# A change to a kernel

A Trainium2 kernel in raw Bass. Each change is traced through the code before it is run; then its result is given, and at the end why.

## The kernel

This version passes the check below. Parts that the changes do not touch are left out, as marked.

~~~python
from contextlib import ExitStack
import numpy as np
import concourse.bass as bass
from concourse import mybir
F32 = mybir.dt.float32
F32R = mybir.dt.float32r
BF16 = mybir.dt.bfloat16
ALU = mybir.AluOpType
ACT = mybir.ActivationFunctionType
AX = mybir.AxisListType
P = 128
NF4 = np.array([-1.0, -0.6961928009986877, -0.5250730514526367, -0.39491748809814453,
                -0.28444138169288635, -0.18477343022823334, -0.09105003625154495, 0.0,
                0.07958029955625534, 0.16093020141124725, 0.24611230194568634,
                0.33791524171829224, 0.44070982933044434, 0.5626170039176941,
                0.7229568362236023, 1.0], dtype=np.float32)
BOUNDS = (NF4[:-1] + NF4[1:]) * np.float32(0.5)
LEVELS = len(BOUNDS)
QBLOCK = 64
EPS = 1e-5
TINY = 1.2e-38
STEEP = float(2.0 ** 64)
def level_bound(i):
    b = BOUNDS[i]
    return float(b if NF4[i + 1] > 0 else np.nextafter(b, np.float32(2.0), dtype=np.float32))
def layer_kernel(nc, x, wq, bq, wk, bk, wv, bv, w1, w2, w3, out):
    B, S, E = x.shape
    T = B * S
    KC = E // P
    H, D = 32, 16
    HID = w1.shape[0]
    NJ = -(-HID // P)
    HLAST = HID - (NJ - 1) * P
    Q4 = 4
    BK, TB = 512, 256
    NBK, NHB = T // BK, T // TB
    TI, GI = TB // Q4, 16
    NG = TI // GI
    GG = NHB * NG
    DV = D + 1
    MV = Q4 * DV
    Q_TERMS = (0, 1, 2, 0, 1, 0)
    K_TERMS = (0, 0, 0, 1, 1, 2)
    TS = TB + 16
    GROUPS = [range(0, 4), range(4, 8), range(8, 10), range(10, NJ)]
    NJG = 4
    ORDER = [(g, b if g % 2 == 0 else NBK - 1 - b) for g in range(len(GROUPS)) for b in range(NBK)]
    NBL = len(ORDER)
    LAST_G = NBL - NBK
    STEPS = [(n, j) for n in range(NBL) for j in GROUPS[ORDER[n][0]]]
    NS = len(STEPS)
    LAST_STEP = [max(s for s in range(NS) if STEPS[s][0] == n) for n in range(NBL)]
    FIRST_STEP = [min(s for s in range(NS) if STEPS[s][0] == n) for n in range(NBL)]
    FIRST_OF = [FIRST_STEP[NBK * g] for g in range(len(GROUPS))]
    LOADS = [n for n in range(NBL) if n < NBK or ORDER[n][1] not in (ORDER[n - 1][1], ORDER[n - 2][1], ORDER[n - 3][1])]
    DRAIN_AT = {}
# ... lines 57 to 59 left out
    def rows_of(j):
        return HLAST if j == NJ - 1 else P
    UNITS = []
    for g, js in enumerate(GROUPS):
        UNITS += [("w", g, j) for j in js] + [("t", g, t) for t in range(2)]
    NU = len(UNITS)
    NU0 = len(GROUPS[0]) + 2
    def turns_of(u):
        kind, g, _ = UNITS[u]
        return [("f", u, s) for s in range(2 if kind == "w" else -(-len(GROUPS[g]) // 2))]
    def valid(g):
        return min(HID, P * (GROUPS[g][-1] + 1)) - P * GROUPS[g][0]
    def even_width(g):
        return -(-valid(g) // QBLOCK) * QBLOCK
    def odd_width(g):
        return -(-(valid(g) + QBLOCK // 2) // QBLOCK) * QBLOCK
    def width(u):
        kind, g, _ = UNITS[u]
        return 2 * E if kind == "w" else even_width(g) + odd_width(g)
    def parts_of(u):
        kind, _, j = UNITS[u]
        return rows_of(j) if kind == "w" else P
    WMAX = max(width(u) for u in range(NU))
    NBMAX = WMAX // QBLOCK
    NY = 3
    NQK, NV, NPV = 5, 4, 4
    xf = x.rearrange("b s e -> (b s) e")
    of = out.rearrange("b s e -> (b s) e")
    w3_pairs = w3.rearrange("(r two) h -> r (two h)", two=2)
    qk_d = nc.dram_tensor("qk_parts", [2, NHB, 3 * E, TS], BF16, kind="Internal").ap()
    v_d = nc.dram_tensor("v_blocks", [NHB, E, TB], F32, kind="Internal").ap()
    dq_d = nc.dram_tensor("dequantised", [NU, P, WMAX], F32, kind="Internal").ap()
    x1_d = nc.dram_tensor("x1_parts", [NBK, P, 2, KC, BK], F32, kind="Internal").ap()
    FIRST_LOAD = 3 * KC * (NBK - 1) + 3
    LV_P = [1, 1, 1, 1, 1, 1, 1, 1, 2, 2, 2, 2] * NBK
    LV_A = [2] * GG
    for b in range(NBK - 1):
        LV_A[8 * b + 10:8 * b + 13] = [1, 1, 1]
    LV_F = [(1, 2)] * 4 + [(2, 2)] + [(1, 2)] * 2 + [(2, 3)] * 8 + [(2, 2)] * (FIRST_OF[2] - 15) + [(3, 3)] * 6
    LV_F += [(0, 0)] * (NS - len(LV_F))
    TURNS = [("w", 0, c) for c in range(KC)] + [("x", 0, c) for c in range(KC)]
    P_TURNS = {}
    for b in range(NBK):
        if b == 0:
            for c in range(KC):
                P_TURNS.setdefault(c, []).append(("w", 1, c))
                P_TURNS.setdefault(KC + c, []).append(("w", 2, c))
        if b + 1 < NBK:
            for c in range(KC):
                P_TURNS.setdefault(3 * KC * b + 2 * KC - 1 + c, []).append(("x", b + 1, c))
    for tau in range(3 * KC * NBK):
        TURNS += P_TURNS.get(tau, [])
    NPT = len(TURNS)
    HEADS = [range(0, 7), range(7, 14), range(14, 21), range(21, 28), range(28, 32)]
    CT_AT, XT_AT, MOMENTS_AT, NORM_AT, F_AT = {}, {}, {}, {}, {}
# ... lines 115 to 121 left out
    LATE = {8 * b + 8 + k: 8 * b + 13 for b in range(NBK - 1) for k in range(2)}
    CONTEXT_AT = {}
    for G in range(GG):
        CONTEXT_AT.setdefault(max(G + 3, LATE.get(G, 0)), []).append(G)
    for G in range(GG):
        TURNS += CT_AT.get(G, []) + XT_AT.get(G, [])
    T_UNITS = [u for u in range(NU0) if UNITS[u][0] == "t"]
    W_UNITS = [u for u in range(NU0) if UNITS[u][0] == "w"]
    TAIL_1 = [("f", u, s) for u in T_UNITS for s in range(2)]
    TAIL_2 = [("f", u, s) for u in W_UNITS[:2] for s in range(2)]
    TURNS += TAIL_1 + TAIL_2
    CT_LAST = [("ct", NBK - 1, k) for k in range(len(HEADS))]
    XT_LAST = [("xt", NBK - 1, c) for c in range(KC)]
    F_TURNS = {0: [("f", W_UNITS[2], 0), ("f", W_UNITS[2], 1), CT_LAST[0]],
               1: [("f", W_UNITS[3], 0), ("f", W_UNITS[3], 1), CT_LAST[1]],
               2: CT_LAST[2:4], 3: CT_LAST[4:], 5: XT_LAST[:2], 6: XT_LAST[2:]}
    MOMENTS_F, NORM_F = 3, 4
    done = 0
    finished = []
    for at, n in enumerate(LV_P + LV_A + [sum(p) for p in LV_F]):
        done += n
        while len(finished) < NU and done >= LEVELS * (len(finished) + 1):
            finished.append(at - len(LV_P) - len(LV_A))
    assert len(finished) == NU and finished[NU0 - 1] < -4
    RELOAD_AT = {}
    at = 7
    for u in range(NU0, NU):
        kind, g, _ = UNITS[u]
        back = finished[u] + 1
        if g == 1:
            back = max(back, 8 if kind == "t" else 4)
        else:
            back = max(back, FIRST_OF[g - 1] + 1)
        at = max(at, back + 1)
        if len(F_TURNS.get(at, [])) >= 2:
            at += 1
        F_TURNS.setdefault(at, []).extend(turns_of(u))
        RELOAD_AT.setdefault(back, []).append(u)
        assert at <= FIRST_OF[g] + (kind == "t"), (u, UNITS[u], at)
    for s in range(NS):
        TURNS += F_TURNS.get(s, [])
    TURN = {key: n for n, key in enumerate(TURNS)}
    HIGH = {key: n for n, key in enumerate(k for k in TURNS if k[0] != "ct")}
    with ExitStack() as both, ExitStack() as proj, ExitStack() as att:
        def sb(name, shape, dt, stack=both):
            return stack.enter_context(nc.sbuf_tensor(name, shape, dt))
        def sem(name):
            return both.enter_context(nc.semaphore(name))
        def bank(name, n):
            return both.enter_context(nc.psum_tensor(name, [P, n, 512], F32))
# ... lines 172 to 187 left out
        nf_acc = sb("nf_acc", [P, 2, WMAX], F32)
# ... lines 189 to 199 left out
        st_0 = [sb(n, [P, H, TS], BF16, att) for n in ("q_st0", "k_st0")]
        v_bd_0 = sb("v_bd_0", [P, MV, TI], F32, att)
        st_1 = [sb(n, [P, H, TS], BF16, att) for n in ("q_st1", "k_st1")]
        stacks = (st_0, st_1)
# ... lines 204 to 209 left out
        v_bd = (v_bd_0, v_bd_1)
# ... lines 211 to 220 left out
        f3_lb = sb("f3_lb", [P, NJG, E], F32R)
        f3_hb = sb("f3_hb", [P, NJG, E], F32R)
        f1_a, f3_a, f1_b, f3_b = (f1_ha, f1_la), (f3_ha, f3_la), (f1_hb, f1_lb), (f3_hb, f3_lb)
        f1, f3 = (f1_a, f1_b), (f3_a, f3_b)
        ps_t = bank("ps_t", 2)
        ps_s = bank("ps_s", 2)
        ps_p = bank("ps_p", 4)
        s_ident = sem("s_ident")
        s_const = sem("s_const")
        s_vzero = sem("s_vzero")
        s_szero = sem("s_szero")
        s_pad = sem("s_pad")
        s_x = [sem(f"s_xin{b}") for b in range(NBK)]
        s_w = [sem(f"s_win{i}") for i in range(3)]
        s_bias = sem("s_bias")
        s_tr = sem("s_tr")
        s_th = sem("s_th")
        s_tl = sem("s_tl")
        s_proj = sem("s_proj")
        s_qh = sem("s_qh")
        s_qr = sem("s_qr")
# ... lines 242 to 264 left out
        s_stx = [sem(f"s_stx{i}") for i in range(2)]
        s_nld = [sem(f"s_nld{i}") for i in range(2)]
        s_nmax = sem("s_nmax")
        s_nden = sem("s_nden")
        s_nrec = sem("s_nrec")
        s_nnorm = sem("s_nnorm")
        s_ny = sem("s_ny")
        s_nacc = sem("s_nacc")
        s_dq = sem("s_dq")
        s_dst = sem("s_dst")
        s_rld = [sem(f"s_rld{u}") for u in range(NU)]
        s_ldx = [sem(f"s_ldx{i}") for i in range(2)]
        s_gate = sem("s_gate")
        s_up = sem("s_up")
        s_silu = sem("s_silu")
        s_hid = sem("s_hid")
        s_hh = sem("s_hh")
        s_hl = sem("s_hl")
        s_down = sem("s_down")
# ... lines 284 to 291 left out
        s_out = sem("s_out")
        def wait(eng, s, value):
            if value > 0:
                eng.wait_ge(s, value)
        def of_slot(n, slot, slots):
            return (n - slot + slots - 1) // slots
        def parts_stored(eng, tiles):
            for r in range(NQK):
                wait(eng, s_stq[r], 32 * of_slot(tiles, r, NQK))
        def values_stored(eng, tiles):
            for r in range(NV):
                wait(eng, s_stv[r], 16 * of_slot(tiles, r, NV))
        def x1_stored(eng, b):
            for r in range(2):
                eng.wait_ge(s_stx[r], 16 * 2 * (b + 1))
        def psum_free(eng, tau):
            b, k = divmod(tau, 3 * KC)
            if k < 2 * KC:
                eng.wait_ge(s_qr, 2 * KC * b + k + 1)
            else:
                eng.wait_ge(s_vev, KC * b + k - 2 * KC + 1)
        def down_over(eng, step):
            n = STEPS[step][0]
            if step == LAST_STEP[n]:
                eng.wait_ge(s_sum, Q4 * (n + 1))
            else:
                eng.wait_ge(s_down, step + 1 - n)
        def load_stacks(eng, hb):
            for b in range(3):
                for i, terms in enumerate((Q_TERMS, K_TERMS)):
                    for half in range(2):
                        part = terms[3 * half + b]
                        eng.dma_start(stacks[hb % 2][i][64 * half + b:64 * half + 64:4].rearrange("r h t -> r (h t)"),
                                      qk_d[i, hb, part * E:(part + 1) * E].rearrange("(r h) t -> r (h t)", h=H)
                                      ).then_inc((s_ldq, s_ldk)[i][hb % 2], 16)
        def load_w(eng, i, q):
            eng.dma_start(wst[32 * q:32 * q + 32, i % 2],
                          (wq, wk, wv)[i].rearrange("(h m q) e -> q h m e", m=KC, q=Q4)[q]).then_inc(s_w[i], 16)
        def load_x(eng, b, e):
            eng.dma_start(part[TI * e:TI * e + TI, cols(b)],
                          xf[BK * b + TB * e:BK * b + TB * e + TB, :].rearrange("(q i) f -> i q f", q=Q4)
                          ).then_inc(s_x[b], 16)
        def blocks(t):
            return t.rearrange("p (b k) -> p b k", k=QBLOCK)
        def turn_bank(key):
            n = TURN[key]
            if n < NPT:
                return (ps_t, ps_s)[n % 4 // 2][:, n % 2]
            return ps_t[:, n % 2]
# ... lines 341 to 356 left out
        def cols(b, e=None):
            return slice(Q4 * b, Q4 * b + Q4)
        block = both.enter_context(nc.Block())
        @block.sync
        def _(sp):
            loaded = [0]
            def load_unit():
                u = loaded[0]
                if u == NU:
                    return
                loaded[0] += 1
                kind, g, k = UNITS[u]
                wait(sp, s_ny, LEVELS * (u - 1))
                if kind == "w":
                    for w in range(2):
                        sp.dma_start(nf_w[0:parts_of(u), u % 2, E * w:E * w + E],
                                     (w1, w2)[w][P * k:P * k + parts_of(u), :]).then_inc(s_nld[u % 2], 16)
                else:
                    rows = w3_pairs[P * k:P * k + P]
                    first, n, odd = P * GROUPS[g][0], even_width(g), odd_width(g)
                    sp.dma_start(nf_w[:, u % 2, 0:n], rows[:, first:first + n]).then_inc(s_nld[u % 2], 16)
                    first += HID - QBLOCK // 2
                    sp.dma_start(nf_w[:, u % 2, n:n + odd], rows[:, first:first + odd]).then_inc(s_nld[u % 2], 16)
            def levels(n, state=[0]):
                state[0] += n
                while loaded[0] < NU and state[0] >= LEVELS * (loaded[0] - 1):
                    load_unit()
            def store_unit(u):
                sp.wait_ge(s_dq, u + 1)
                sp.dma_start(dq_d[u, 0:parts_of(u), 0:width(u)], nf_acc[0:parts_of(u), u % 2, 0:width(u)]).then_inc(s_dst, 16)
            stored = [0]
            def store_units(slot):
                while stored[0] < NU and finished[stored[0]] < slot:
                    store_unit(stored[0])
                    stored[0] += 1
            def reload(u):
                kind, g, k = UNITS[u]
                sp.wait_ge(s_dst, 16 * (u + 1))
                if g == 1 and kind == "t":
                    x1_stored(sp, NBK - 1)
                if g >= 2:
                    sp.wait_ge(s_sum, Q4 * NBK * (g - 1))
                if kind == "w":
                    at = P * (k - GROUPS[g][0])
                    for w in range(2):
                        sp.dma_start(f1[g % 2][1][0:parts_of(u), w, :, at:at + P].bitcast(F32),
                                     dq_d[u, 0:parts_of(u), E * w:E * w + E].rearrange("p (c k) -> p c k", c=KC)
                                     ).then_inc(s_rld[u], 16)
                else:
                    for r, first in enumerate((0, even_width(g) + QBLOCK // 2)):
                        home = f3[g % 2][1][:, :, TB * k + P * r:TB * k + P * r + P].bitcast(F32)
                        whole = valid(g) // P
                        if whole:
                            sp.dma_start(home[:, 0:whole], dq_d[u, :, first:first + P * whole].rearrange(
                                "p (j h) -> p j h", h=P)).then_inc(s_rld[u], 16)
                        if valid(g) % P:
                            sp.dma_start(home[:, whole, 0:valid(g) % P],
                                         dq_d[u, :, first + P * whole:first + valid(g)]).then_inc(s_rld[u], 16)
            def load_v(hb):
                for q in range(Q4):
                    sp.dma_start(v_bd[hb % 2][32 * q:32 * q + 32, DV * q:DV * q + D],
                                 v_d[hb].rearrange("(d t) s -> t d s", d=D)[:, :, TI * q:TI * q + TI]
                                 ).then_inc(s_ldv[hb % 2], 16)
            for q in range(2):
                load_w(sp, 0, q)
# ... lines 422 to 439 left out
            for tau in range(3 * KC * NBK + 1):
                b, k = divmod(tau - 1, 3 * KC)
                if tau and k < 2 * KC:
                    i, m = divmod(k, KC)
                    n = 2 * KC * b + k
                    sp.wait_ge(s_ql, n + 1)
                    for e in range(2):
                        sp.dma_start(qk_d[i, 2 * b + e].rearrange("(a f) t -> f a t", a=3)[P * m:P * m + P],
                                     qk_p[:, n % NQK, :, TB * e:TB * e + TS]).then_inc(s_stq[n % NQK], 16)
                elif tau:
                    m = k - 2 * KC
                    n = KC * b + m
                    sp.wait_ge(s_vev, n + 1)
                    sp.dma_start(v_d[2 * b:2 * b + 2, P * m:P * m + P].rearrange("e f t -> f e t"),
                                 v_t[:, n % NV].rearrange("p (e t) -> p e t", e=2)).then_inc(s_stv[n % NV], 16)
                store_units(tau - len(LV_P) - len(LV_A))
                if tau < len(LV_P):
                    levels(LV_P[tau])
                if tau == FIRST_LOAD:
                    parts_stored(sp, 2 * KC)
                    sp.wait_ge(s_szero, 2)
                    load_stacks(sp, 0)
                    values_stored(sp, KC)
                    sp.wait_ge(s_vzero, 1 + Q4)
                    load_v(0)
            sp.wait_ge(s_szero, 4)
            load_stacks(sp, 1)
            for G in range(GG):
                hb, g = divmod(G, NG)
                store_units(G - len(LV_A))
                levels(LV_A[G])
                if g == 1 and hb + 1 < NHB:
                    if hb:
                        sp.wait_ge(s_pv, NG * hb)
                    else:
                        sp.wait_ge(s_vzero, 2 + 2 * Q4)
                    values_stored(sp, KC * ((hb + 1) // 2 + 1))
                    load_v(hb + 1)
                if g == 3 and hb + 2 < NHB:
                    sp.wait_ge(s_score, NG * hb + NG)
                    parts_stored(sp, 2 * KC * ((hb + 2) // 2 + 1))
                    load_stacks(sp, hb + 2)
                if G == GG - NG:
                    sp.wait_ge(s_score, GG - NG)
                    for u in T_UNITS + W_UNITS:
                        reload(u)
                for key in XT_AT.get(G, []):
# ... lines 487 to 489 left out
            def load_x1(n):
                b = ORDER[n][1]
                if n < 2:
                    sp.wait_ge(s_score, GG)
                else:
                    sp.wait_ge(s_up, LAST_STEP[max(k for k in range(n) if ORDER[k][1] == (b + 2) % NBK)] + 1)
                x1_stored(sp, b)
                sp.dma_start(x1_hl[b % 2][:].bitcast(F32), x1_d[b]).then_inc(s_ldx[b % 2], 16)
            def store_out(n, q):
                b = ORDER[n][1]
                sp.wait_ge(s_o, Q4 * (n - LAST_G) + q + 1)
                for e in range(2):
                    t0 = BK * b + TB * e + TI * q
                    sp.dma_start(of[t0:t0 + TI, :], part[TI * e:TI * e + TI, Q4 * b + q]).then_inc(s_out, 16)
            load_x1(0)
            load_x1(1)
            for s in range(NS):
                n, j = STEPS[s]
                store_units(s)
                levels(sum(LV_F[s]))
                if s == 4:
                    sp.wait_ge(s_pv, GG)
                    sp.wait_ge(s_tr, TURN[CT_LAST[-1]] + 1)
                for u in RELOAD_AT.get(s, []):
                    reload(u)
                for key in F_TURNS.get(s, []):
                    if key[0] == "xt":
                        _, bb, c = key
                        sp.wait_ge(s_tl, TURN[key] + 1)
                        sp.dma_start(x1_d[bb, :, :, c], x1_st[:, c % 2].bitcast(F32)).then_inc(s_stx[c % 2], 16)
                for m in LOADS:
                    if m >= 2 and s == LAST_STEP[max(k for k in range(m) if ORDER[k][1] == (ORDER[m][1] + 2) % NBK)]:
                        load_x1(m)
                for m in DRAIN_AT.get(s, []):
# ... lines 524 to 531 left out
        def _(pool):
            pool.memset(qk_p[:, :, :, BK:], 0.0).then_inc(s_pad, 1)
            pool.memset(ident[:], 0.0).then_inc(s_ident, 1)
            pool.wait_ge(s_ident, 1)
            pool.affine_select(out=ident[:], in_=ident[:], compare_op=ALU.not_equal, fill=1.0, base=0,
                               pattern=[[-1, P]], channel_multiplier=1).then_inc(s_ident, 1)
            for i in range(LEVELS):
                pool.memset(bound_b[:, i:i + 1], -level_bound(i) * STEEP).then_inc(s_const, 1)
            pool.memset(half_neg[:], -0.5).then_inc(s_const, 1)
            pool.wait_ge(s_const, LEVELS + 1)
            level = [0]
            def normalise(u):
                p, w = parts_of(u), width(u)
                pool.wait_ge(s_nrec, u + 1)
                v = blocks(nf_w[0:p, u % 2, 0:w])
                pool.tensor_tensor(v, v, nf_rec[0:p, 0:w // QBLOCK].unsqueeze(2).to_broadcast(
                    [p, w // QBLOCK, QBLOCK]), ALU.mult).then_inc(s_nnorm, 1)
            def scale(u):
                p, w = parts_of(u), width(u)
                pool.wait_ge(s_nacc, LEVELS * (u + 1))
                acc = blocks(nf_acc[0:p, u % 2, 0:w])
                pool.tensor_tensor(acc, acc,
                                   nf_max[0:p, u % 2, 0:w // QBLOCK].unsqueeze(2).to_broadcast(
                                       [p, w // QBLOCK, QBLOCK]), ALU.mult).then_inc(s_dq, 1)
            def around(n):
                for at in range(level[0], min(level[0] + n, LEVELS * NU)):
                    u, i = divmod(at, LEVELS)
                    if i == 8 and u + 1 < NU:
                        normalise(u + 1)
                    if i == LEVELS - 1:
                        scale(u)
                level[0] = min(level[0] + n, LEVELS * NU)
            def clear(slot):
                if slot:
                    pool.wait_ge(s_vzero, 1 + Q4)
                    pool.wait_ge(s_ql, 2 * KC * NBK)
                    parts_stored(pool, 2 * KC * NBK)
                    values_stored(pool, KC * NBK)
                pool.memset(v_bd[slot][:], 0.0).then_inc(s_vzero, 1)
                pool.wait_ge(s_vzero, (1 + Q4) * slot + 1)
                for q in range(Q4):
                    pool.memset(v_bd[slot][32 * q:32 * q + 32, DV * q + D], 1.0).then_inc(s_vzero, 1)
                pool.wait_ge(s_vzero, (1 + Q4) * (slot + 1))
            def clear_stacks(slot):
                if slot:
                    pool.wait_ge(s_proj, 3 * KC * NBK)
                else:
                    pool.wait_ge(s_proj, 3 * KC * (NBK - 1))
                for st in stacks[slot]:
                    pool.memset(st[:].bitcast(F32), 0.0).then_inc(s_szero, 1)
            clear(0)
            normalise(0)
            for tau in range(3 * KC * NBK):
                if tau == 3 * KC * (NBK - 1):
                    clear_stacks(0)
                around(LV_P[tau])
            clear_stacks(1)
            clear(1)
            for G in range(GG):
                around(LV_A[G] // 2)
                if G in MOMENTS_AT:
                    b = MOMENTS_AT[G]
                    pool.wait_ge(s_ve, b + 1)
                    pool.tensor_tensor(rstd[:], ve[:], half_neg[:], ALU.pow).then_inc(s_rstd, 1)
                around(LV_A[G] - LV_A[G] // 2)
            for s in range(NS):
                around(LV_F[s][0])
                if s == MOMENTS_F:
                    pool.wait_ge(s_ve, NBK)
                    pool.tensor_tensor(rstd[:], ve[:], half_neg[:], ALU.pow).then_inc(s_rstd, 1)
                around(LV_F[s][1])
            for n in range(Q4 * NBK):
                q = n % Q4
                pool.wait_ge(s_ve2, n + 1)
                wait(pool, s_o, n - Q4 + 1)
                pool.tensor_tensor(rstd[:, q:q + 1], ve[:, q:q + 1], half_neg[:, 0:1], ALU.pow).then_inc(s_rstd2, 1)
        @block.scalar
        def _(act):
            level = [0]
            def steep(n):
                for at in range(level[0], min(level[0] + n, LEVELS * NU)):
                    u, i = divmod(at, LEVELS)
                    p, w = parts_of(u), width(u)
                    if i == 0:
                        act.wait_ge(s_nnorm, u + 1)
                    wait(act, s_nacc, at - NY + 1)
                    act.activation(nf_y[0:p, at % NY, 0:w], nf_w[0:p, u % 2, 0:w], ACT.Identity,
                                   bias=bound_b[0:p, i:i + 1], scale=STEEP).then_inc(s_ny, 1)
                level[0] = min(level[0] + n, LEVELS * NU)
            def high(key):
                act.wait_ge(s_tr, TURN[key] + 1)
                kind, k, c = key
                if kind == "w":
                    dst, src = w_hl[k][:, 0, c], turn_bank(key)
                elif kind == "x":
                    if k >= 2:
                        act.wait_ge(s_proj, 3 * KC * (k - 1))
                    dst, src = x_hl[k % 2][:, 0, c], turn_bank(key)
                elif kind == "xt":
                    wait(act, s_stx[c % 2], 16 * (2 * k + c // 2))
                    dst, src = x1_st[:, c % 2, 0], turn_bank(key)
                else:
                    src, dst = turn_shape(key)
                    dst = dst[0]
                    g = UNITS[k][1]
                    if g == 0:
                        act.wait_ge(s_score, GG)
                    elif g == 1:
                        x1_stored(act, NBK - 1)
                    else:
                        act.wait_ge(s_sum, Q4 * NBK * (g - 1))
                act.activation(dst, src, ACT.Copy).then_inc(s_th, 1)
            def part_high(n):
                b, k = divmod(n, 2 * KC)
                i, m = divmod(k, KC)
                tau = 3 * KC * b + k
                act.wait_ge(s_proj, tau + 1)
                wait(act, s_stq[n % NQK], 32 * (n // NQK))
                act.activation(qk_p[:, n % NQK, 0, 0:BK], ps_p[:, tau % 3], ACT.Identity,
                               bias=bias[:, i, m:m + 1]).then_inc(s_qh, 1)
            def part_middle(n):
                i = n % (2 * KC) // KC
                act.wait_ge(s_qr, n + 1)
                act.activation(qk_p[:, n % NQK, 1, 0:BK], qk_r[:, n % 3], ACT.Copy).then_inc(s_qm, 1)
            def value(n):
                b, m = divmod(n, KC)
                tau = 3 * KC * b + 2 * KC + m
                act.wait_ge(s_proj, tau + 1)
                wait(act, s_stv[n % NV], 16 * (n // NV))
                act.activation(v_t[:, n % NV], ps_p[:, tau % 3], ACT.Identity, bias=bias[:, 2, m:m + 1]
                               ).then_inc(s_vev, 1)
            def exp(G):
                act.wait_ge(s_ssub, G + 1)
                act.activation(prob[:, G % 2], prob[:, G % 2], ACT.Exp, scale=1.0 / float(np.sqrt(np.float32(D)))
                               ).then_inc(s_exp, 1)
            def context(G):
                hb, g = divmod(G, NG)
                b, e = divmod(hb, 2)
                act.wait_ge(s_pv, G + 1)
                if e == 0 and g == 0 and b:
                    act.wait_ge(s_tr, TURN[("ct", b - 1, len(HEADS) - 1)] + 1)
                at = TI * e + GI * g
                act.activation(ctx[:, :, at:at + GI],
                               ps_p[0:MV, (G + 3) % NPV].rearrange("p (i h) -> p h i", h=H), ACT.Copy
                               ).then_inc(s_ctx, 1)
            def norm_1(b):
                act.wait_ge(s_nmr, b + 1)
                for q in range(Q4):
                    t = part[:, Q4 * b + q]
                    act.activation(t, t, ACT.Identity, bias=nmr[:, q:q + 1], scale=rstd[:, q:q + 1]
                                   ).then_inc(s_x1, 1)
            def norm_2(n, q):
                act.wait_ge(s_nmr2, Q4 * (n - LAST_G) + q + 1)
                t = part[:, Q4 * ORDER[n][1] + q]
                act.activation(t, t, ACT.Identity, bias=nmr[:, q:q + 1], scale=rstd[:, q:q + 1]).then_inc(s_o, 1)
# ... lines 687 to 714 left out
            for G in range(GG):
                for at in CONTEXT_AT.get(G, []):
                    context(at)
                steep(LV_A[G] // 2)
                exp(G)
                for key in XT_AT.get(G, []):
                    high(key)
                if G in NORM_AT:
                    norm_1(NORM_AT[G])
                steep(LV_A[G] - LV_A[G] // 2)
            context(GG - 3)
            for key in TAIL_1:
                high(key)
            context(GG - 2)
            for key in TAIL_2:
                high(key)
            context(GG - 1)
            for s in range(NS):
                n, j = STEPS[s]
                rows = rows_of(j)
                act.wait_ge(s_gate, s + 1)
                wait(act, s_hl, s - 1)
                act.activation(silu[0:rows, s % 2], ps_s[0:rows, 0], ACT.Silu).then_inc(s_silu, 1)
                steep(LV_F[s][0])
                act.wait_ge(s_hid, s + 1)
                if s >= 2:
                    down_over(act, s - 2)
                act.activation(hid_hl[0:rows, s % 2, 0], silu[0:rows, s % 2], ACT.Copy).then_inc(s_hh, 1)
                for key in F_TURNS.get(s, []):
                    if key[0] != "ct":
                        high(key)
# ... lines 746 to 756 left out
        def _(pe):
            def three(dst, wh, wl, rh, rl, start, stop):
                pe.matmul(dst, wh, rh, start=start, stop=False)
                pe.matmul(dst, wh, rl, start=False, stop=False)
                return pe.matmul(dst, wl, rh, start=False, stop=stop)
            def turn(key):
                n = TURN[key]
                wait(pe, s_tl, n - 3 if n < NPT else n - 1)
                kind, k, c = key
                dst = turn_bank(key)
# ... lines 767 to 783 left out
                else:
                    u, s = k, c
                    kind, g, k = UNITS[u]
                    pe.wait_ge(s_rld[u], 64 if kind == "t" and valid(g) > P and valid(g) % P else 32)
                    if kind == "w":
                        rows, jj = rows_of(k), k - GROUPS[g][0]
# ... lines 790 to 799 left out
            def project(tau):
# ... lines 801 to 804 left out
                if k == 0:
                    pe.wait_ge(s_th, HIGH[("x", b, KC - 1)] + 1)
                    pe.wait_ge(s_tl, TURN[("x", b, KC - 1)] + 1)
                if b == 0 and m == 0:
                    pe.wait_ge(s_th, HIGH[("w", i, KC - 1)] + 1)
                    pe.wait_ge(s_tl, TURN[("w", i, KC - 1)] + 1)
                w, xx = w_hl[i], x_hl[b % 2]
                for c in range(KC):
                    t = three(ps_p[:, tau % 3], w[:, 0, c, m * P:(m + 1) * P], w[:, 1, c, m * P:(m + 1) * P],
                              xx[:, 0, c], xx[:, 1, c], c == 0, c == KC - 1)
                t.then_inc(s_proj, 1)
            def scores(G):
                hb, g = divmod(G, NG)
                if g == 0:
                    pe.wait_ge(s_ldq[hb % 2], 16 * 6 * (hb // 2 + 1))
                    pe.wait_ge(s_ldk[hb % 2], 16 * 6 * (hb // 2 + 1))
                wait(pe, s_ssub, G - 1)
                q_st, k_st = stacks[hb % 2]
                for i in range(GI):
                    for q in range(Q4):
                        s = q * TI + g * GI + i
                        t = pe.matmul(ps_s[32 * q:32 * q + 32, G % 2, i * H:(i + 1) * H],
                                      q_st[:, :, s], k_st[:, :, s], start=True, stop=True)
                t.then_inc(s_score, 1)
            def values(G):
                hb, g = divmod(G, NG)
                if G == 0:
                    pe.wait_ge(s_vev, KC * NBK)
                if g == 0:
                    pe.wait_ge(s_ldv[hb % 2], 16 * Q4 * (hb // 2 + 1))
                pe.wait_ge(s_probT, G + 1)
                wait(pe, s_ctx, G - NPV + 1)
                for i in range(GI):
                    t = pe.matmul(ps_p[0:MV, (G + 3) % NPV, i * H:(i + 1) * H], v_bd[hb % 2][:, :, g * GI + i],
                                  probT[:, G % 2, i], start=True, stop=True)
                t.then_inc(s_pv, 1)
            def gate_up(s):
# ... lines 842 to 844 left out
                if s == FIRST_STEP[n]:
                    pe.wait_ge(s_ldx[b % 2], 16 * sum(ORDER[m][1] % 2 == b % 2 for m in LOADS if m <= n))
                if n % NBK == 0:
                    last = ("f", UNITS.index(("w", g, j)), 1)
# ... lines 849 to 851 left out
                for w, s_done in enumerate((s_gate, s_up)):
                    if s == 0:
                        pe.wait_ge(s_ssub, GG)
                    wait(pe, (s_silu, s_hid)[w], s)
                    fh, fl = (t[:, w, :, jj * P:jj * P + rows] for t in f1[g % 2])
                    for c in range(KC):
# ... lines 858 to 860 left out
            def down(s):
# ... lines 862 to 873 left out
                for q in range(Q4):
                    if s == FIRST_STEP[n]:
                        wait(pe, s_drain, Q4 * (n - 1) + q + 1)
                    hh, hl = (hid_hl[0:rows, s % 2, a, q * P:(q + 1) * P] for a in range(2))
                    t = three(ps_p[:, q], hh, hl, fh, fl, s == FIRST_STEP[n], s == LAST_STEP[n])
# ... lines 879 to 915 left out
        def _(dve):
            level = [0]
            def biggest(u):
                p, w = parts_of(u), width(u)
                dve.wait_ge(s_nld[u % 2], 32 * (u // 2 + 1))
                wait(dve, s_dq, u - 1)
                dve.tensor_reduce(nf_max[0:p, u % 2, 0:w // QBLOCK], blocks(nf_w[0:p, u % 2, 0:w]), AX.X, ALU.max,
                                  apply_absolute_value=True).then_inc(s_nmax, 1)
            def denominator(u):
                p, nb = parts_of(u), width(u) // QBLOCK
                dve.wait_ge(s_nmax, u + 1)
                dve.tensor_scalar(nf_den[0:p, 0:nb], nf_max[0:p, u % 2, 0:nb], TINY, None, ALU.max
                                  ).then_inc(s_nden, 1)
            def reciprocal(u):
                p, nb = parts_of(u), width(u) // QBLOCK
                dve.wait_ge(s_nden, u + 1)
                dve.reciprocal(nf_rec[0:p, 0:nb], nf_den[0:p, 0:nb]).then_inc(s_nrec, 1)
            BEFORE = {6: biggest, 7: denominator, 8: reciprocal}
            def lift(n):
                for at in range(level[0], min(level[0] + n, LEVELS * NU)):
                    u, i = divmod(at, LEVELS)
                    p, w = parts_of(u), width(u)
                    acc, y = nf_acc[0:p, u % 2, 0:w], nf_y[0:p, at % NY, 0:w]
                    dve.wait_ge(s_ny, at + 1)
                    if i == 0:
                        wait(dve, s_dst, 16 * (u - 1))
                        dve.tensor_scalar(acc, y, float(NF4[1]), float(NF4[0]), ALU.min, ALU.max
                                          ).then_inc(s_nacc, 1)
                    else:
                        dve.wait_ge(s_nacc, at)
                        dve.scalar_tensor_tensor(out=acc, in0=y, scalar=float(NF4[i + 1]), in1=acc,
                                                 op0=ALU.min, op1=ALU.max).then_inc(s_nacc, 1)
                    if i in BEFORE and u + 1 < NU:
                        BEFORE[i](u + 1)
                level[0] = min(level[0] + n, LEVELS * NU)
            def low(key):
                dve.wait_ge(s_th, HIGH[key] + 1)
                kind, k, c = key
                src = turn_bank(key)
                if kind == "w":
                    hi, lo = w_hl[k][:, 0, c], w_hl[k][:, 1, c]
                elif kind == "x":
                    hi, lo = x_hl[k % 2][:, 0, c], x_hl[k % 2][:, 1, c]
                elif kind == "xt":
                    hi, lo = x1_st[:, c % 2, 0], x1_st[:, c % 2, 1]
                else:
                    src, (hi, lo) = turn_shape(key)
                dve.tensor_tensor(lo, src, hi.bitcast(F32), ALU.subtract).then_inc(s_tl, 1)
            def part_rest(n):
                b, k = divmod(n, 2 * KC)
                i, m = divmod(k, KC)
                dve.wait_ge(s_qh, n + 1)
                dve.scalar_tensor_tensor(out=qk_r[:, n % 3], in0=ps_p[:, (3 * KC * b + k) % 3],
                                         scalar=bias[:, i, m:m + 1], in1=qk_p[:, n % NQK, 0, 0:BK],
                                         op0=ALU.add, op1=ALU.subtract).then_inc(s_qr, 1)
            def part_low(n):
                i = n % (2 * KC) // KC
                dve.wait_ge(s_qm, n + 1)
                dve.tensor_tensor(qk_p[:, n % NQK, 2, 0:BK], qk_r[:, n % 3], qk_p[:, n % NQK, 1, 0:BK],
                                  ALU.subtract).then_inc(s_ql, 1)
            def scores_of(G):
                return ps_s[:, G % 2].rearrange("p (i t) -> p i t", t=H)
            def highest(G):
                dve.wait_ge(s_score, G + 1)
                dve.tensor_reduce(smax[:, G % 2], scores_of(G), AX.X, ALU.max).then_inc(s_smax, 1)
            def shift(G):
                dve.wait_ge(s_smax, G + 1)
                dve.tensor_tensor(prob[:, G % 2], scores_of(G), smax[:, G % 2].unsqueeze(2).to_broadcast([P, GI, H]),
                                  ALU.subtract).then_inc(s_ssub, 1)
            def swap(G):
                dve.wait_ge(s_exp, G + 1)
                wait(dve, s_pv, G - 1)
                dve.transpose(probT[:, G % 2].rearrange("p i h -> p (i h)"),
                              prob[:, G % 2].rearrange("p i h -> p (i h)")).then_inc(s_probT, 1)
# ... lines 990 to 1004 left out
            def moments(b):
                dve.wait_ge(s_y, len(HEADS) * (b + 1))
                for q in range(Q4):
                    dve.bn_stats(st6[:, q], part[:, Q4 * b + q]).then_inc(s_bn, 1)
                for q in range(Q4):
                    dve.wait_ge(s_bn, Q4 * b + q + 1)
                    dve.bn_aggr(mv[:, q], st6[:, q]).then_inc(s_mv, 1)
                dve.wait_ge(s_mv, Q4 * (b + 1))
                dve.tensor_scalar(ve[:], mv[:, :, 1], EPS, None, ALU.add).then_inc(s_ve, 1)
            def mean_shift(b):
                dve.wait_ge(s_rstd, b + 1)
                dve.scalar_tensor_tensor(out=nmr[:], in0=mv[:, :, 0], scalar=-1.0, in1=rstd[:],
                                         op0=ALU.mult, op1=ALU.mult).then_inc(s_nmr, 1)
# ... lines 1018 to 1037 left out
            for G in range(GG):
# ... lines 1039 to 1042 left out
                if G in NORM_AT:
                    mean_shift(NORM_AT[G])
                lift(LV_A[G] // 2)
                for key in CT_AT.get(G, []):
                    add_context(key)
                if G in MOMENTS_AT:
                    moments(MOMENTS_AT[G])
                for key in XT_AT.get(G, []):
                    low(key)
                lift(LV_A[G] - LV_A[G] // 2)
            swap(GG - 1)
            for key in TAIL_1 + TAIL_2:
                low(key)
            def drain(n):
                b = ORDER[n][1]
                for q in range(Q4):
                    dve.wait_ge(s_sum, Q4 * n + q + 1)
                    t = part[:, Q4 * b + q]
                    dve.tensor_tensor(t, ps_p[:, q], t, ALU.add).then_inc(s_drain, 1)
                    if n >= LAST_G:
                        a = Q4 * (n - LAST_G) + q + 1
                        dve.wait_ge(s_drain, Q4 * n + q + 1)
                        dve.bn_stats(st6[:, q], t).then_inc(s_bn2, 1)
                        if q:
                            shift_2(a - 1, q - 1)
                        dve.wait_ge(s_bn2, a)
                        dve.bn_aggr(mv[:, q], st6[:, q]).then_inc(s_mv2, 1)
                        dve.wait_ge(s_mv2, a)
                        dve.tensor_scalar(ve[:, q:q + 1], mv[:, q, 1:2], EPS, None, ALU.add).then_inc(s_ve2, 1)
                if n >= LAST_G:
                    shift_2(Q4 * (n - LAST_G) + Q4, Q4 - 1)
            def shift_2(a, q):
                dve.wait_ge(s_rstd2, a)
                dve.scalar_tensor_tensor(out=nmr[:, q:q + 1], in0=mv[:, q, 0:1], scalar=-1.0, in1=rstd[:, q:q + 1],
                                         op0=ALU.mult, op1=ALU.mult).then_inc(s_nmr2, 1)
# ... lines 1078 to 1102 left out
_INS = ["L0_attn_hidden_states", "L0_attn_wq", "L0_attn_bq", "L0_attn_wk", "L0_attn_bk", "L0_attn_wv",
        "L0_attn_bv", "L0_ffn_w1", "L0_ffn_w2", "L0_ffn_w3"]
def kernel(**inputs):
# ... lines 1106 to 1109 left out
    for name in _INS:
        a = np.ascontiguousarray(inputs[name])
        arrays[f"in_{name}"] = a
        args.append(nc.dram_tensor(f"in_{name}", a.shape, mybir.dt.from_np(a.dtype), kind="ExternalInput").ap())
    shape = inputs["L0_attn_hidden_states"].shape
    args.append(nc.dram_tensor("out_0", shape, F32, kind="ExternalOutput").ap())
# ... lines 1116 to 1119 left out
~~~

## The check

Each version is built for the chip and then run in the instruction-level simulator with its race detector on. The run must end, and the outputs must be finite and agree with the reference within bounds. A version can fail by a data race, a semaphore race, a deadlock, NaN or inf, wrong values, a read of memory that it has not written, or a refusal by the build. The simulator fills memory that was never written with NaN and refuses most reads of bytes that still belong to an earlier tile.

## Change 1, to the kernel above

~~~diff
--- before.py
+++ after.py
@@ -90,12 +90,13 @@
     v_d = nc.dram_tensor("v_blocks", [NHB, E, TB], F32, kind="Internal").ap()
     dq_d = nc.dram_tensor("dequantised", [NU, P, WMAX], F32, kind="Internal").ap()
     x1_d = nc.dram_tensor("x1_parts", [NBK, P, 2, KC, BK], F32, kind="Internal").ap()
-    FIRST_LOAD = 3 * KC * (NBK - 1) + 3
+    FIRST_LOAD = 3 * KC * (NBK - 1) + 1
     LV_P = [1, 1, 1, 1, 1, 1, 1, 1, 2, 2, 2, 2] * NBK
     LV_A = [2] * GG
     for b in range(NBK - 1):
         LV_A[8 * b + 10:8 * b + 13] = [1, 1, 1]
-    LV_F = [(1, 2)] * 4 + [(2, 2)] + [(1, 2)] * 2 + [(2, 3)] * 8 + [(2, 2)] * (FIRST_OF[2] - 15) + [(3, 3)] * 6
+    LV_T = (2, 3)
+    LV_F = [(1, 2)] * 2 + [(1, 1)] * 2 + [(1, 2)] + [(2, 2)] * (FIRST_OF[2] - 5) + [(3, 4)] * 4 + [(3, 3)] * 2
     LV_F += [(0, 0)] * (NS - len(LV_F))
     TURNS = [("w", 0, c) for c in range(KC)] + [("x", 0, c) for c in range(KC)]
     P_TURNS = {}
@@ -132,24 +133,24 @@
     TURNS += TAIL_1 + TAIL_2
     CT_LAST = [("ct", NBK - 1, k) for k in range(len(HEADS))]
     XT_LAST = [("xt", NBK - 1, c) for c in range(KC)]
-    F_TURNS = {0: [("f", W_UNITS[2], 0), ("f", W_UNITS[2], 1), CT_LAST[0]],
-               1: [("f", W_UNITS[3], 0), ("f", W_UNITS[3], 1), CT_LAST[1]],
-               2: CT_LAST[2:4], 3: CT_LAST[4:], 5: XT_LAST[:2], 6: XT_LAST[2:]}
-    MOMENTS_F, NORM_F = 3, 4
+    F_TURNS = {0: [("f", W_UNITS[2], 0), ("f", W_UNITS[2], 1)], 1: [("f", W_UNITS[3], 0), ("f", W_UNITS[3], 1)],
+               2: CT_LAST[:2], 3: CT_LAST[2:4], 4: CT_LAST[4:], 6: XT_LAST[:2], 7: XT_LAST[2:]}
+    MOMENTS_F, NORM_F = 4, 5
+    BEFORE_F = len(LV_P) + len(LV_A) + 1
     done = 0
     finished = []
-    for at, n in enumerate(LV_P + LV_A + [sum(p) for p in LV_F]):
+    for at, n in enumerate(LV_P + LV_A + [sum(p) for p in [LV_T] + LV_F]):
         done += n
         while len(finished) < NU and done >= LEVELS * (len(finished) + 1):
-            finished.append(at - len(LV_P) - len(LV_A))
-    assert len(finished) == NU and finished[NU0 - 1] < -4
+            finished.append(at - BEFORE_F)
+    assert len(finished) == NU and finished[NU0 - 1] < -5
     RELOAD_AT = {}
-    at = 7
+    at = 8
     for u in range(NU0, NU):
         kind, g, _ = UNITS[u]
         back = finished[u] + 1
         if g == 1:
-            back = max(back, 8 if kind == "t" else 4)
+            back = max(back, 9 if kind == "t" else 5)
         else:
             back = max(back, FIRST_OF[g - 1] + 1)
         at = max(at, back + 1)
@@ -227,8 +228,8 @@
         ps_p = bank("ps_p", 4)
         s_ident = sem("s_ident")
         s_const = sem("s_const")
-        s_vzero = sem("s_vzero")
-        s_szero = sem("s_szero")
+        s_vzero = [sem(f"s_vzero{i}") for i in range(2)]
+        s_szero = [sem(f"s_szero{i}") for i in range(2)]
         s_pad = sem("s_pad")
         s_x = [sem(f"s_xin{b}") for b in range(NBK)]
         s_w = [sem(f"s_win{i}") for i in range(3)]
@@ -452,27 +453,35 @@
                     sp.wait_ge(s_vev, n + 1)
                     sp.dma_start(v_d[2 * b:2 * b + 2, P * m:P * m + P].rearrange("e f t -> f e t"),
                                  v_t[:, n % NV].rearrange("p (e t) -> p e t", e=2)).then_inc(s_stv[n % NV], 16)
-                store_units(tau - len(LV_P) - len(LV_A))
+                store_units(tau - BEFORE_F)
                 if tau < len(LV_P):
                     levels(LV_P[tau])
                 if tau == FIRST_LOAD:
+                    sp.wait_ge(s_proj, 3 * KC * (NBK - 1))
+                    sp.wait_ge(s_vzero[0], Q4)
+                    for st in st_0:
+                        sp.dma_start(st[3::4].rearrange("r h t -> r (h t)"),
+                                     v_bd_0[3::4].rearrange("r m t -> r (m t)").bitcast(BF16)).then_inc(s_szero[0], 16)
                     parts_stored(sp, 2 * KC)
-                    sp.wait_ge(s_szero, 2)
                     load_stacks(sp, 0)
                     values_stored(sp, KC)
-                    sp.wait_ge(s_vzero, 1 + Q4)
+                    sp.wait_ge(s_vzero[0], 2 * Q4)
                     load_v(0)
-            sp.wait_ge(s_szero, 4)
+            sp.wait_ge(s_proj, 3 * KC * NBK)
+            sp.wait_ge(s_szero[0], 16 * 2)
+            for st, zero in zip(st_1, st_0):
+                sp.dma_start(st[3::4].rearrange("r h t -> r (h t)"), zero[3::4].rearrange("r h t -> r (h t)")
+                             ).then_inc(s_szero[1], 16)
             load_stacks(sp, 1)
             for G in range(GG):
                 hb, g = divmod(G, NG)
-                store_units(G - len(LV_A))
+                store_units(G - len(LV_A) - 1)
                 levels(LV_A[G])
                 if g == 1 and hb + 1 < NHB:
                     if hb:
                         sp.wait_ge(s_pv, NG * hb)
                     else:
-                        sp.wait_ge(s_vzero, 2 + 2 * Q4)
+                        sp.wait_ge(s_vzero[1], 2 * Q4)
                     values_stored(sp, KC * ((hb + 1) // 2 + 1))
                     load_v(hb + 1)
                 if g == 3 and hb + 2 < NHB:
@@ -501,13 +510,14 @@
                 for e in range(2):
                     t0 = BK * b + TB * e + TI * q
                     sp.dma_start(of[t0:t0 + TI, :], part[TI * e:TI * e + TI, Q4 * b + q]).then_inc(s_out, 16)
+            levels(sum(LV_T))
             load_x1(0)
             load_x1(1)
             for s in range(NS):
                 n, j = STEPS[s]
                 store_units(s)
                 levels(sum(LV_F[s]))
-                if s == 4:
+                if s == 5:
                     sp.wait_ge(s_pv, GG)
                     sp.wait_ge(s_tr, TURN[CT_LAST[-1]] + 1)
                 for u in RELOAD_AT.get(s, []):
@@ -563,30 +573,25 @@
                 level[0] = min(level[0] + n, LEVELS * NU)
             def clear(slot):
                 if slot:
-                    pool.wait_ge(s_vzero, 1 + Q4)
                     pool.wait_ge(s_ql, 2 * KC * NBK)
                     parts_stored(pool, 2 * KC * NBK)
                     values_stored(pool, KC * NBK)
-                pool.memset(v_bd[slot][:], 0.0).then_inc(s_vzero, 1)
-                pool.wait_ge(s_vzero, (1 + Q4) * slot + 1)
                 for q in range(Q4):
-                    pool.memset(v_bd[slot][32 * q:32 * q + 32, DV * q + D], 1.0).then_inc(s_vzero, 1)
-                pool.wait_ge(s_vzero, (1 + Q4) * (slot + 1))
-            def clear_stacks(slot):
-                if slot:
-                    pool.wait_ge(s_proj, 3 * KC * NBK)
-                else:
-                    pool.wait_ge(s_proj, 3 * KC * (NBK - 1))
-                for st in stacks[slot]:
-                    pool.memset(st[:].bitcast(F32), 0.0).then_inc(s_szero, 1)
+                    pool.memset(v_bd[slot][:, DV * q:DV * q + DV], 0.0).then_inc(s_vzero[slot], 1)
+            def ones(slot):
+                pool.wait_ge(s_vzero[slot], Q4)
+                for q in range(Q4):
+                    pool.memset(v_bd[slot][32 * q:32 * q + 32, DV * q + D], 1.0).then_inc(s_vzero[slot], 1)
+                pool.wait_ge(s_vzero[slot], 2 * Q4)
             clear(0)
             normalise(0)
             for tau in range(3 * KC * NBK):
-                if tau == 3 * KC * (NBK - 1):
-                    clear_stacks(0)
+                if tau == FIRST_LOAD:
+                    pool.wait_ge(s_szero[0], 16 * 2)
+                    ones(0)
                 around(LV_P[tau])
-            clear_stacks(1)
             clear(1)
+            ones(1)
             for G in range(GG):
                 around(LV_A[G] // 2)
                 if G in MOMENTS_AT:
@@ -594,6 +599,7 @@
                     pool.wait_ge(s_ve, b + 1)
                     pool.tensor_tensor(rstd[:], ve[:], half_neg[:], ALU.pow).then_inc(s_rstd, 1)
                 around(LV_A[G] - LV_A[G] // 2)
+            around(sum(LV_T))
             for s in range(NS):
                 around(LV_F[s][0])
                 if s == MOMENTS_F:
@@ -726,9 +732,11 @@
             for key in TAIL_1:
                 high(key)
             context(GG - 2)
+            steep(LV_T[0])
             for key in TAIL_2:
                 high(key)
             context(GG - 1)
+            steep(LV_T[1])
             for s in range(NS):
                 n, j = STEPS[s]
                 rows = rows_of(j)
@@ -816,6 +824,7 @@
             def scores(G):
                 hb, g = divmod(G, NG)
                 if g == 0:
+                    pe.wait_ge(s_szero[hb % 2], 16 * 2)
                     pe.wait_ge(s_ldq[hb % 2], 16 * 6 * (hb // 2 + 1))
                     pe.wait_ge(s_ldk[hb % 2], 16 * 6 * (hb // 2 + 1))
                 wait(pe, s_ssub, G - 1)
@@ -1051,8 +1060,12 @@
                     low(key)
                 lift(LV_A[G] - LV_A[G] // 2)
             swap(GG - 1)
-            for key in TAIL_1 + TAIL_2:
+            for key in TAIL_1:
                 low(key)
+            lift(LV_T[0])
+            for key in TAIL_2:
+                low(key)
+            lift(LV_T[1])
             def drain(n):
                 b = ORDER[n][1]
                 for q in range(Q4):
~~~

### Trace

1. The hunks, in order.
   - `FIRST_LOAD` moves from +3 to +1. `LV_T` is new and `LV_F` is rewritten (level schedule).
   - `MOMENTS_F`, `NORM_F` and the reload floors shift by one step, `F_TURNS` moves its `CT_LAST` and `XT_LAST` turns later, and `BEFORE_F` is new.
   - `s_vzero` and `s_szero` become lists of two.
   - SP zeroes rows 3::4 of `st_0` by DMA from `v_bd_0`, and those of `st_1` from `st_0`. `clear_stacks` is gone.
   - SP's `store_units` arguments shift by one, `levels(sum(LV_T))` is added, and `s == 4` becomes `s == 5`.
   - Pool's `clear` is split into `clear` and `ones`. Pool waits for `s_szero[0]` at `FIRST_LOAD` and runs `around(sum(LV_T))`.
   - ACT gains two `steep`, DVE two `lift`, and PE a wait on `s_szero` in `scores`.

2. Sizes. `LV_P` has 12 entries per block, so KC = 4 and E = 512. HID and NBK are not printed. Taking NBK = 4 and NJ = 11 gives GG = 32, groups of 4, 4, 2, 1, FIRST_OF = 0, 16, 32, 40, NS = 44, NU = 19, and 285 levels. Old sum: 64 + 55 + 166 = 285. The match supports these sizes. New: 64 + 55 + 5 + (6+4+3+108+28+12 = 161) = 285, so all units finish.

3. Are the zero copies well shaped? `st[3::4]` is 32 rows of 32·272 = 8704 bf16. `v_bd_0[3::4]` is 32 rows of 68·64 = 4352 fp32, which is 8704 bf16. The partition step is in dim 0, as in `load_stacks`, and SBUF-to-SBUF by DMA is legal. Shapes agree.

4. Is every stack byte written without `clear_stacks`? `load_stacks` writes rows 64·half+b stepping 4 for b = 0, 1, 2: 96 rows of full H·TS. Rows 3 mod 4 come from the zero copy. PE reads after both `s_szero[hb % 2]` ≥ 32 and the load counts. All 128 rows are covered, and later `load_stacks` never touch rows 3::4.

5. Is the source really zero? Four memsets cover `DV*q:DV*q+DV`, so 0..67. SP waits `s_vzero[0]` ≥ 4. Could `ones` supply some of those four counts? `ones(0)` waits Q4 itself and comes after `s_szero[0]` ≥ 32, hence after the copy has landed. `load_v(0)` waits 8. For slot 1 the source is `st_0[3::4]`, read after SP's `s_szero[0]` wait. The value 32 is the full count of two DMAs, which the Trainium skill's DMA page requires. No race here.

6. Does the DMA write over projection buffers still in use? The old memsets of `st_0` waited for `s_proj` 36 and those of `st_1` for 48. SP now waits for the same values before the zero copies and before `load_stacks`. `clear(1)` lost the preceding `s_proj` 48, but it waits for `values_stored(16)`. Those stores follow `s_vev` 16, and `value` waits on `s_proj` up to 48. Closed by that chain.

7. Does Pool's new wait at tau = 37 deadlock? SP at tau 37 first waits `s_ql` ≥ 25, for tile 24 of tau 36. Pool has then done levels 0..48 and next owes `normalise(4)` at level 53 and `scale(3)` at 59. ACT first needs `normalise(4)` at level 60, in tau 46. `biggest(4)` needs `s_dq` ≥ 3, met by level 44. So, as far as the levels go, ACT and DVE can run to tau 45 without Pool, far enough for tile 24. SP then issues the copies, which releases Pool, whose `ones` releases SP's wait for 8. `part_high` needs a store from SP only at n = 30. There is no cycle.

8. Is loading two slots earlier safe? `parts_stored(sp, 8)` and `values_stored(sp, 4)` name block 0 alone. Reuse of a `qk_p` slot waits for its earlier store, so a later tile cannot fill that count.

9. Tail. After the G loop 119 levels are done. `steep(2)` does 119 and 120, needing `s_nacc` 117 and 118, both met. `steep(3)` does 121..123, needing 119, 120, 121. `lift(2)` precedes TAIL_2's `low` and supplies 121. Level 120 needs `s_nnorm` 9, issued at level 113, and in `lift` `s_dst` 16·7. Unit 6 ends at level 105 inside the G loop and is stored in a later G slot. SP's `levels(5)` loads unit 9 after `s_ny` 120, produced by `steep(2)` before any need of `load_x1`. Closes.

10. Slot numbers. BEFORE_F = 81. SP at G uses G − 33, and `finished` for that slot is 48 + G − 81 = G − 33. Unit 7 ends in the tail, at −1, and is stored by `store_units(0)`. Consistent.

11. Reload schedule. Cumulative levels are 127, 130, 132, 134, 137 after steps 0..4, then +4 to 245 at step 31, then 252, 259, 266, 273, 279, 285. Units 8..18 end at 4, 8, 11, 15, 19, 23, 26, 30, 33, 35, 37. Turns for units 6..18 fall at 8, 9, 10, 11, 13, 17, 21, 25, 28, 32, 35, 37, 39. Limits: unit 11 (kind t) 17 ≤ 17, unit 15 32 ≤ 33, the rest looser. The build assertion holds.

12. Unit 11's turn at step 17 uses the whole allowance, while the old schedule put it at 16. `down(16)` must come after that turn. ACT at step 17 waits for gate 17, `s_hl` 16, `s_nacc` in `steep`, hid 17 and `down_over(15)` before the turn's `high`, so it does not itself need `down(16)`. PE's step order is left out. `down_over(act, s - 2)` fits a `down` that lags by one step, as does the assertion's `+ (kind == "t")`.

13. A batch of 4 exceeds NY = 3. `steep` at its fourth level a+3 waits `s_nacc` ≥ a+1, one lift of the same batch; batches of 3 needed none. The printed ACT lines put `high` before the second `steep`, so DVE's `low` for that step is not held by it. The rest of DVE's step is left out. Nothing printed makes the first level of DVE's second `lift` wait for the end of ACT's second `steep`.

14. Shifted steps. CT_LAST runs at 2..4, moments at 4, norm at 5, XT at 6..7: the same relations as before. SP's wait for CT_LAST moves to 5, ahead of the reloads of units 6..8 at 5. Kind-t reloads of group 1 start at 12, after the XT stores at 7. The unit 10 load occurs at step 4, so SP blocking at step 5 starves nobody.

15. Operands: Pool's ones start at partitions 0, 32, 64, 96 and the memsets stay in SBUF. No SBUF or PSUM allocation grows.

16. Weighing. No fault follows from the printed lines. The riskiest new access is the DMA read of `v_bd_0[3::4]` beside Pool's ones, closed by `pool.wait_ge(s_szero[0], 16 * 2)`. What remains is a hang through unseen PE or DVE order, from the turn at step 17 or the batch of 4. A pass is expected.

Verdict before the run: it passes the check (chance of passing: 79 in 100).

### Result

The version failed with a semaphore race.

~~~text
SemaphoreRace: SP (I-534) waits for semaphore $165 s_dst >= 128, which can be met by SP (I-518) (incremented it to 128) and also by SP (I-527) (incremented it to 144): on hardware the wait may pass after either.
~~~

## Trying a fix

The wait for 128 is `reload(7)`, which needs stores 0 to 7. Increments 128 and 144 belong to the stores of units 7 and 8. The new `LV_F` reaches 134 levels after step 3 and 137 after step 4, so unit 8, complete at 135, is stored at slot 5. The group 1 floor, raised from 4 to 5, puts `reload(7)` into that slot behind `store_units(5)`. Formerly it came at slot 4. Nothing orders store 8 after store 7's increments, so its counts may fill the wait. One repair is to supply that order. Waiting in `store_unit` for all earlier stores also covers DVE's `wait(dve, s_dst, 16 * (u - 1))`, whose text leaves the same opening, and needs no moved reload floor.

~~~diff
--- before.py
+++ after.py
@@ -385,4 +385,5 @@
             def store_unit(u):
                 sp.wait_ge(s_dq, u + 1)
+                wait(sp, s_dst, 16 * u)
                 sp.dma_start(dq_d[u, 0:parts_of(u), 0:width(u)], nf_acc[0:parts_of(u), u % 2, 0:width(u)]).then_inc(s_dst, 16)
             stored = [0]
~~~

Each store is now issued after the full count of every earlier store. Any wait for 16 times k stores is therefore safe: the increments it does not count follow the ones it counts. The added wait covers only DMAs that SP has already issued, so it adds no cycle and takes no space. The remaining risk is a fault that the race hid, such as the turn at step 17 or the batch of four levels against left-out PE and DVE lines. Chance of passing: 83 in 100.

The patched version passed the check.

The run confirms that ordering each store after the earlier stores removes the reported race, and it met no second fault; the patched version was not run on a chip. The patch cures the fault. It gives up the overlap of successive unit stores, since SP now waits for each to land. A wait in `reload` for `16 * stored[0]` would be another place for SP's wait, but it would leave DVE's wait as it is. DVE's opening was read from the text and not tested alone. The slot and level numbers rest on sizes that step 2 of the trace inferred, since HID and NBK are not printed; the counts 128 and 144 in the message fit them.

## Why change 1 failed

The deciding rule is on the Trainium skill's DMA page: early engine completions of a later DMA can fill the count meant for an earlier one. Before the change, program order protected the reload, since its wait came one step ahead of the next unit's store on the same semaphore.

A chip could be harmed: the reload could then read `dq_d` too early (not run).

The trace in hindsight. Step 14 failed. It closed the shifted steps with "the same relations as before", said of CT_LAST, moments, norm and XT, and passed over one relation that had changed: where the group 1 reloads stand against unit 8's store. Step 11 had "Units 8..18 end at 4" and step 14 had the reloads of units 6..8 at step 5. Putting these beside `store_units(s)`, which precedes the `RELOAD_AT` loop, would have shown the fault.

Step 10 checked only that the slot numbers agreed. Step 9 quoted `s_dst` 16·7 but did not ask which stores could be outstanding together. Step 5 applied the full-count rule to `s_szero[0]`, where the wait covers both DMAs, and the trace did not apply it to `s_dst`, where a wait names an earlier DMA while a later one is in flight.

The trace's level sums and unit ends recount correctly with its sizes. Its remaining worry, a hang from step 17 or the batch of 4, is not what the message reports, and the patched version ran to its end with both in place. Step 16's "No fault follows from the printed lines" was false: the floor, `store_unit`, `reload` and SP's step loop are all printed.

To carry over. When a schedule constant moves a wait on a DMA semaphore shared by successive transfers, list which later transfers on that semaphore are issued before the wait and whether something has awaited the earlier one before the later one is issued.
